# A change to a kernel

A Trainium2 kernel in raw Bass. Each change is traced through the code before it is run; then its result is given, and at the end why.

## The inputs

From the reference program:

~~~python
kernel_name = 'mk_decoder_postln_d1_seqx_r4_1db7b8'
~~~

The reference program's inputs, by name, type and shape:

~~~text
x: float32 [8, 512, 256]
ctx_1024: float32 [8, 512, 256]
L0_attn_Wq: float32 [256, 256]
L0_attn_Wkv: float32 [256, 512]
L0_attn_q_g: float32 [16]
L0_attn_q_b: float32 [16]
L0_attn_k_g: float32 [16]
L0_attn_k_b: float32 [16]
L0_attn_Wwin: float32 [256, 32]
L0_attn_bwin: float32 [32]
L0_attn_Wout: float32 [256, 256]
L0_ffn_router_w: float32 [8, 256]
L0_ffn_expert_w1: float32 [8, 1024, 256]
L0_ffn_expert_w2: float32 [8, 256, 1024]
~~~

## The kernel

This version passes the check below. Parts that the changes do not touch are left out, as marked.

~~~python
from contextlib import ExitStack
import concourse.bass as bass
from concourse import mybir
F32 = mybir.dt.float32
I32 = mybir.dt.int32
U32 = mybir.dt.uint32
BF16 = mybir.dt.bfloat16
F16 = mybir.dt.float16
ALU = mybir.AluOpType
ACT = mybir.ActivationFunctionType
AX = mybir.AxisListType
P = 128
B, L, E = 8, 512, 256
T = B * L
C = E // P
H, D = 16, 16
K = 17
R = K // 2
CHUNK = T // P
ROWS = CHUNK + 2 * R
GROUPS = 4
GROUP = CHUNK // GROUPS
PER = L // CHUNK
PARTS = ((0, 8), (8, 16), (16, 24), (24, 30), (30, 32))
LAG = 14
QKVW = 3 * E + 2 * H
EPS = 1e-5
SCALE = D ** -0.5
PENALTY = 1e4
W0 = (K + 1) // 2
WEIGHT_LOADS = 16 * (4 * C + 5 + 2)
QT = L // P
TILES = T // P
MASKED = 1e10
LOW = 10856
N_EXP, TOP, F = 8, 2, 1024
FB = F // P
EW = C * F
PIECES = CHUNK
PIECE = N_EXP * EW // PIECES
F32_BIAS, F32_MANT = 127, 23
TOP_BITS = 15
X_BITS = 11
SLOTS = TOP * T // P + N_EXP
EXP_BITS = N_EXP.bit_length() - 1
PART = TOP * T // P // 4
AT_IDENT = 0
AT_REACH = AT_IDENT + P
AT_MASK = AT_REACH + K
AT_BELOW = AT_MASK + P
AT_COUNT = AT_BELOW + P
AT_TILE = AT_COUNT + P
AT_ROW = AT_TILE + TOP * TILES
AT_SPILL = AT_ROW + 1
N_CONST = AT_SPILL + 1
# ... lines 56 to 70 left out
def steps(eng, n, body, peeled=2, start=0, unrolled=2):
    first = max(start, peeled)
    for t in range(start, first):
        body(t, t % 2, t // 2)
    if first < n:
        with eng.Fori(first // unrolled, n // unrolled) as i:
            for v in range(unrolled):
                body(unrolled * i + v, v % 2, unrolled // 2 * i + v // 2)
def quads(eng, n, body, peeled=4):
    for t in range(peeled):
        body(t, t % 4, t // 4)
    with eng.Fori(peeled // 4, n // 4) as i:
        for v in range(4):
            body(4 * i + v, v, i)
def past(t, k):
    return not isinstance(t, int) or t >= k
def group(ap, g):
    return ap[:, g * GROUP:(g + 1) * GROUP]
def row(ap, t):
    return ap[:, bass.ds(t, 1)]
def decoder_layer(nc, x, x_steps, ctx, ctx_t, Wq, Wkv, q_g, q_b, k_g, k_b, Wwin, bwin, Wout,
                  router_t, w1_t, w2_t, shape_consts, out):
    stack = ExitStack()
    with stack:
        def sb(name, shape, dt=F32):
            return stack.enter_context(nc.sbuf_tensor(name, shape, dt))
        def sem(name):
            return stack.enter_context(nc.semaphore(name))
        x1_dram = nc.dram_tensor("x1_dram", [T, E], F32, kind="Internal").ap()
# ... lines 100 to 107 left out
        def carve(region, start, *shape):
            n = 1
            for m in shape:
                n *= m
            names = " ".join("abcd"[:len(shape)])
            ap = region[:, start:start + n]
            if len(shape) > 1:
                ap = ap.rearrange(f"p ({names}) -> p {names}", **dict(zip("abcd", shape)))
            return ap
        def next_low(phase, *shape):
            start = low_used.get(phase, 0)
            n = 1
            for m in shape:
                n *= m
            low_used[phase] = start + n
            assert start + n <= LOW, (phase, start + n)
            return carve(low, start, *shape)
# ... lines 125 to 132 left out
        x2_dram = nc.dram_tensor("x2_dram", [T, E], F32, kind="Internal").ap()
# ... lines 134 to 180 left out
        sum_dram = nc.dram_tensor("sum_dram", [T + P, E], F32, kind="Internal").ap()
        sum_group = sum_dram[0:T, :].rearrange("(g l) e -> g l e", l=QT * P)
        out_group = out.rearrange("(g l) e -> g l e", l=QT * P)
        gate_dram = nc.dram_tensor("gate_dram", [TOP * T, 1], F32, kind="Internal").ap()
# ... lines 185 to 210 left out
        q_all = carve(big, 0, CHUNK, E)
# ... lines 212 to 221 left out
        newton = carve(mid, 20 * E, CHUNK, 2 * H)
        w_in = next_low("window", C, QKVW)
        x_step = next_low("window", 2, C, P)
        win = next_low("window", CHUNK, 2 * H)
        gains = next_low("window", 2, D)
        head_sum = next_low("window", 2, 2 * H)
        gate = carve(low, 0, CHUNK, R + 1, H)
        low_used["window"] = CHUNK * (R + 1) * H
        w_out = next_low("window", C, E)
        biases = next_low("window", 2, D)
        sharp = next_low("window", CHUNK, H)
        edge = next_low("window", CHUNK, H)
        stats = next_low("window", CHUNK, 6)
        mean1 = next_low("window", CHUNK)
        rstd1 = next_low("window", CHUNK)
        spread1 = next_low("window", 2, GROUP)
        score = next_low("window", 2, K * H)
        prob = next_low("window", 2, K * H)
        peak = next_low("window", 2, H)
        total = next_low("window", 2, H)
        inv_total = next_low("window", 2, H)
        w_piece = next_low("window", 2, PIECE)
        w_squares = next_low("window", 2, PIECES)
        w_sum = next_low("window", 2)
        mixed_t = next_low("window", 2, C, P)
        tanh_y = next_low("window", 2, E)
        x_res = next_low("window", 2, E)
        y_sb = next_low("window", 2, E)
        bn6 = next_low("window", 2, 6)
        psum = stack.enter_context(nc.psum_tensor("psum", [P, 8, 512], F32))
        q_psum = psum[:, 2:4, 0:E]
        raw = psum[:, 6, 0:K * H]
        last_inv = psum[:, 6, K * H:K * H + H]
        weights_loaded = sem("weights_loaded")
        fills_made = sem("fills_made")
        halo_zeroed = sem("halo_zeroed")
        x_step_loaded = [sem("x_step_loaded0"), sem("x_step_loaded1")]
        qkv_done = sem("qkv_done")
        silu_done = sem("silu_done")
        centred = sem("centred")
        squared = sem("squared")
        var_done = sem("var_done")
        halo_loaded = sem("halo_loaded")
        sig_done = sem("sig_done")
        gained = sem("gained")
        var_eps = sem("var_eps")
# ... lines 268 to 281 left out
        av_ready = sem("av_ready")
        av_used = sem("av_used")
        mixed_copied = sem("mixed_copied")
        y_done = sem("y_done")
        tanh_done = sem("tanh_done")
        x1_last = sem("x1_last")
        norm1_shift = sem("norm1_shift")
        norm1_step = sem("norm1_step")
        last_prob = sem("last_prob")
        last_av_ready = sem("last_av_ready")
        y_parts = sem("y_parts")
        x_res_loaded = [sem("x_res_loaded0"), sem("x_res_loaded1")]
        res_done = sem("res_done")
        res_kept = sem("res_kept")
        moment_step = sem("moment_step")
        mean_added = sem("mean_added")
        var_made = sem("var_made")
        rstd_ready = sem("rstd_ready")
        x1_ready = sem("x1_ready")
        x1_stored = sem("x1_stored")
        prob_made = sem("prob_made")
        head_mean_summed = sem("head_mean_summed")
        silu_y_made = sem("silu_y_made")
        res_summed = sem("res_summed")
        qk_multiplied = sem("qk_multiplied")
# ... lines 307 to 402 left out
            def load_x_step(t, u, i):
                if past(t, 2):
                    sp.wait_ge(qkv_done, t - 1)
                src = x_steps[bass.ds(t, 1)].rearrange("a (c q) p -> q (a c) p", q=P)
                sp.dma_start(x_step[:, u], src).then_inc(x_step_loaded[u], 16)
# ... lines 408 to 419 left out
            def load_x_res(t, u, i):
                if past(t, 1):
                    sp.wait_ge(w_squared, 2 * t)
                for k, w in enumerate((w1_t, w2_t)):
                    parts = w.rearrange("e r c -> (e r c)").rearrange("(n p x) -> n p x", p=P, x=PIECE)
                    sp.dma_start(w_piece[:, k, :], parts[bass.ds(t, 1)].rearrange("a p x -> p (a x)")).then_inc(w_piece_loaded, 16)
                if past(t, 2):
                    sp.wait_ge(res_kept, t - 1)
                sp.dma_start(x_res[:, u, :], x_chunk[:, bass.ds(t, 1), :].rearrange("p a e -> p (a e)")).then_inc(x_res_loaded[u], 16)
# ... lines 429 to 452 left out
            def store_x2(b, u):
                sp.wait_ge(x2_ready, QT * (b + 1))
                sp.dma_start(x2_seq[bass.ds(b, 1)].rearrange("a (t p) e -> p (a t) e", p=P),
                             x2[:, bass.ds(QT * b, QT), :]).then_inc(x2_stored[u], 16)
# ... lines 457 to 466 left out
            def load_sums(g, v):
                if g >= 4:
                    sp.wait_ge(out_ready, QT * (g - 3))
                sp.dma_start(sum3[:, v], sum_group[g].rearrange("(p t) e -> p t e", p=P)).then_inc(y_loaded[v], 16)
# ... lines 471 to 479 left out
            def project(t, u, i):
                pe.wait_ge(x_step_loaded[u], 16 * i + 16)
                if past(t, 2):
                    pe.wait_ge(silu_done, t - 1)
                for c in range(C):
                    nc.tensor.matmul(psum[:, u, :], x_step[:, u, c, :], w_in[:, c, 0:512],
                                     start=(c == 0), stop=(c == C - 1))
                for c in range(C):
                    nc.tensor.matmul(psum[:, 2 + u, 0:QKVW - 512], x_step[:, u, c, :], w_in[:, c, 512:QKVW],
                                     start=(c == 0), stop=False, skip_group_check=True)
                nc.tensor.matmul(psum[:, 2 + u, E:E + 2 * H], ones_row, b_win[:, :],
                                 start=False, stop=True, skip_group_check=True).then_inc(qkv_done, 1)
# ... lines 492 to 517 left out
            def transpose_x1(u, c):
                for t in range(QT):
                    last = nc.tensor.transpose(psum[:, 4 + c, t * P:(t + 1) * P], x1_n[:, u, t, c * P:(c + 1) * P], ident)
                last.then_inc(x1t_done, 1)
# ... lines 522 to 562 left out
            def transpose_x2(b, b_u):
                pe.wait_ge(normed2, QT * (b + 1))
                for c in range(C):
                    for t in range(QT):
                        last = nc.tensor.transpose(psum[:, 6 + c, t * P:(t + 1) * P],
                                                   x1_n[:, b_u, t, c * P:(c + 1) * P], ident)
                last.then_inc(x2t_done, 1)
            def route(b):
                pe.wait_ge(x2t_copied, b + 1)
                for t in range(QT):
                    for c in range(C):
                        last = nc.tensor.matmul(psum[:, 7, t * N_EXP:(t + 1) * N_EXP], x2_t[:, c, t * P:(t + 1) * P],
                                                router_w[:, c, :], start=(c == 0), stop=(c == C - 1))
                last.then_inc(router_done, 1)
# ... lines 577 to 602 left out
            def block_of(w, e, k, at, n):
                return w[:, bass.ds(e, 1), k, at:at + n].rearrange("p a n -> p (a n)")
            def transpose_rows(s, v, i):
                pe.wait_ge(rows_loaded[v], 16 * i + 16)
                for c in range(C):
                    last = nc.tensor.transpose(psum[:, v % 2, c * P:(c + 1) * P], rows[:, v, c * P:(c + 1) * P], ident)
                last.then_inc(rows_t_done, 1)
            def up(u, e, j):
                dst = psum[:, 2 + 2 * u + j // 4, j % 4 * P:(j % 4 + 1) * P]
                for k, (w, x) in enumerate(((w_high, rows_hi), (w_high, rows_lo), (w_low, rows_hi))):
                    for c in range(C):
                        last = nc.tensor.matmul(dst, block_of(w, e, 0, c * F + j * P, P), x[:, u, c * P:(c + 1) * P],
                                                start=(k == 0 and c == 0), stop=(k == 2 and c == C - 1))
                return last
            def down(u, e, j):
                both = w_parts[:, bass.ds(e, 1), 2:4, j * E:(j + 1) * E].rearrange("p a k n -> p (a k) n")
                high = w_parts[:, bass.ds(e, 1), 2:3, j * E:(j + 1) * E].rearrange("p a k n -> p (a k) n")
                nc.tensor.matmul(psum[:, 6 + u, :], hid_hi[:, u, j * P:(j + 1) * P], both, start=(j == 0), stop=False,
                                 skip_group_check=True)
                return nc.tensor.matmul(psum[:, 6 + u, E:2 * E], hid_lo[:, u, j * P:(j + 1) * P], high, start=False,
                                        stop=(j == FB - 1), skip_group_check=True)
# ... lines 624 to 639 left out
            def expert(word, at):
                pair, second = divmod(at, 2)
                return (word >> (EXP_BITS * (second - 2 * pair))) & (N_EXP - 1)
            def load_word(i):
                return pe.value_load(slot_word[0:1, bass.ds(i, 1)], min_val=0, max_val=N_EXP ** 8 - 1)
            def four_lots(i):
                word = load_word(2 * i + 1)
                for v in range(4):
                    s, u = 4 * i + v, v % 2
                    transpose_rows(s, v, i)
                    products(s, u, expert(word, v - 3) if past(s, 1) else None, expert(word, v - 5) if past(s, 3) else None)
# ... lines 651 to 659 left out
        def _(act):
            def square(t, u):
                act.wait_ge(centred, t + 1)
                if past(t, 2):
                    act.wait_ge(var_done, t - 1)
                nc.scalar.activation(sq_qk[:, u, :], cen_qk[:, u, :], ACT.Square).then_inc(squared, 1)
            def silu(t, u, i):
                act.wait_ge(qkv_done, t + 1)
                if past(t, 2):
                    act.wait_ge(centred, t - 1)
                nc.scalar.activation(act_qk[:, u, :], psum[:, u, :], ACT.Silu)
                nc.scalar.activation(row(v_all, t + R), psum[:, 2 + u:3 + u, 0:E], ACT.Silu)
                nc.scalar.activation(row(win, t), psum[:, 2 + u:3 + u, E:E + 2 * H], ACT.Silu).then_inc(silu_done, 1)
                if past(t, 1):
                    square(t - 1, 1 - u)
            def head_roots(g):
                act.wait_ge(var_eps, g + 1)
                nc.scalar.activation(group(head_rstd, g), group(head_var, g), ACT.Sqrt).then_inc(root_done, 1)
# ... lines 678 to 689 left out
            def mixed_out(t, u):
                act.wait_ge(av_used, 2 * t + 2)
                if past(t, 2):
                    act.wait_ge(y_done, t - 1)
                nc.scalar.activation(mixed_t[:, u], psum[:, u:u + 1, 0:C * P].rearrange("p a (c n) -> p (a c) n", n=P),
                                     ACT.Copy).then_inc(mixed_copied, 1)
                act.wait_ge(y_done, t + 1)
                if past(t, 2):
                    act.wait_ge(res_summed, t - 1)
                nc.scalar.activation(tanh_y[:, u, :], psum[:, 4 + u, 0:E], ACT.Tanh, scale=0.5).then_inc(tanh_done, 1)
                nc.scalar.activation(y_sb[:, u, :], psum[:, 4 + u, 0:E], ACT.Copy)
                act.wait_ge(tanh_done, t + 1)
                nc.scalar.activation(tanh_y[:, u, :], tanh_y[:, u, :], ACT.Copy, scale=0.5, bias=0.5).then_inc(y_parts, 1)
            def copy_queries(t, u):
                if past(t, 2):
                    act.wait_ge(qk_multiplied, t - 1)
                nc.scalar.activation(q_psum[:, u:u + 1, :], row(q_all, t), ACT.Copy).then_inc(q_beside, 1)
            def window(t, u, i, more=True):
                act.wait_ge(score_ready, t + 1)
                nc.scalar.activation(score[:, u, :], score[:, u, :], ACT.Exp, scale=SCALE).then_inc(exp_done, 1)
                if more:
                    copy_queries(t + 2, u)
                if past(t, 2):
                    mixed_out(t - 2, u)
                if past(t, 3):
                    keep(t - 3, 1 - u)
                if past(t, LAG):
                    norm1(t - LAG)
                square_weights(t, u, i)
            def square_weights(t, u, i):
                act.wait_ge(w_piece_loaded, 32 * t + 32)
                for k in range(2):
                    nc.scalar.activation(w_piece[:, k, :], w_piece[:, k, :], ACT.Square,
                                         accum_out=w_squares[:, k, bass.ds(t, 1)]).then_inc(w_squared, 1)
            def keep(t, u):
                act.wait_ge(res_done, t + 1)
                nc.scalar.activation(row(q_all, t), x_res[:, u:u + 1, :], ACT.Copy)
                nc.scalar.activation(row(stats, t), bn6[:, u:u + 1, :], ACT.Copy).then_inc(res_kept, 1)
            def norm1(t):
                if not isinstance(t, int) or t % GROUP == 0:
                    act.wait_ge(norm1_shift, t // GROUP + 1)
                nc.scalar.activation(row(q_all, t), row(q_all, t), ACT.Identity, bias=mean1[:, bass.ds(t, 1)],
                                     scale=rstd1[:, bass.ds(t, 1)]).then_inc(x1_ready, 1)
            act.wait_ge(q_ready, GROUPS)
            for t in range(2):
                copy_queries(t, t)
            steps(act, CHUNK - 2, window, LAG)
            for t in range(CHUNK - 2, CHUNK):
                window(t, t % 2, t // 2, more=False)
            for t in range(CHUNK - LAG, PARTS[2][1]):
                norm1(t)
            mixed_out(CHUNK - 2, 0)
            keep(CHUNK - 3, 1)
            mixed_out(CHUNK - 1, 1)
            keep(CHUNK - 2, 0)
            keep(CHUNK - 1, 1)
            def copy_x1t(b):
                for c in range(C):
                    act.wait_ge(x1t_done, 2 * b + c + 1)
                    if past(b, 2):
                        act.wait_ge(router_done, b - 1)
                    nc.scalar.activation(x1_t[:, c, :], psum[:, 4 + c, :], ACT.Copy).then_inc(tok_copied, 1)
            def attend(b, u, i, more=True):
                if past(b, 2):
                    high_part(b - 2, 1)
                def exp(t):
                    act.wait_ge(peak_ready, 2 * b + t // (QT // 2) + 1)
                    if t >= 2:
                        act.wait_ge(pt_done, QT * b + t - 1)
                    elif past(b, 1):
                        act.wait_ge(pt_done, QT * b + t - 1)
                    nc.scalar.activation(probs[:, t % 2, 0:(t + 1) * P], psum[:, t, 0:(t + 1) * P], ACT.Exp,
                                         bias=bias2[:, u, t:t + 1], scale=1.0 / E ** 0.5,
                                         accum_out=row_sum[:, u, t:t + 1]).then_inc(exp2_done, 1)
                def copy(t):
                    act.wait_ge(pt_done, QT * b + t + 1)
                    if t < 2 and past(b, 1):
                        act.wait_ge(router_done, b)
                    if t >= 2:
                        act.wait_ge(av_done, QT * b + t - 1)
                    elif past(b, 1):
                        act.wait_ge(av_done, QT * b + t - 1)
                    nc.scalar.activation(probs_t[:, t % 2, 0:t + 1, :], psum[:, 4 + t % 2, 0:(t + 1) * P].rearrange(
                        "p (k n) -> p k n", n=P), ACT.Copy).then_inc(pt_copied, 1)
                if past(b, 1):
                    keep_x2(b - 1, 1 - u)
# ... lines 776 to 788 left out
            def high_part(e, k):
                act.wait_ge(w_scaled, 1)
                act.wait_ge(w_loaded, 32 * e + 32)
                if k or past(e, 1):
                    act.wait_ge(w_low_made, 2 * e + k)
                nc.scalar.activation(w_high[:, bass.ds(e, 1), k, 0:EW], w_f32[:, bass.ds(e, 1), k, :],
                                     ACT.Copy, scale=w_scale[:, k:k + 1]).then_inc(w_high_made, 1)
            def keep_x2(b, u):
                act.wait_ge(normed2, QT * (b + 1))
                nc.scalar.activation(x2[:, bass.ds(QT * b, QT), :], x1_n[:, u], ACT.Copy).then_inc(x2_ready, QT)
            def x2_transposed(b):
                act.wait_ge(x2t_done, b + 1)
                nc.scalar.activation(x2_t[:, :, :], psum[:, 6:8, :], ACT.Copy).then_inc(x2t_copied, 1)
            act.wait_ge(x1_last, CHUNK - PARTS[3][0])
            copy_x1t(0)
# ... lines 804 to 813 left out
            def lot(s, v, i):
                u = v % 2
                act.wait_ge(rows_t_done, s + 1)
                nc.scalar.activation(rows_hi[:, u, :], psum[:, u, 0:E], ACT.Copy, scale=2.0 ** X_BITS).then_inc(rows_high, 1)
                if past(s, 3):
                    result_beside(s - 3, (v + 1) % 4, i if v == 3 else i - 1)
                if past(s, 1):
                    gelu(s - 1, 1 - u)
            def result_beside(s, v, i):
                u = v % 2
                act.wait_ge(down_done, s + 1)
                act.wait_ge(gate_loaded[v], 16 * i + 16)
                if past(s, 2):
                    act.wait_ge(y_copied, s - 1)
                nc.scalar.activation(y_side[:, u, :], psum[:, 6 + u, E:2 * E], ACT.Identity,
                                     scale=gate_col[:, v, :]).then_inc(y_beside, 1)
            def gelu(s, u):
                act.wait_ge(up_done, s + 1)
                if past(s, 2):
                    act.wait_ge(hid_low, s - 1)
                nc.scalar.activation(hid[:, u, :].rearrange("p (h f) -> p h f", h=2), psum[:, 2 + 2 * u:4 + 2 * u, :], ACT.Gelu,
                                     scale=up_scale).then_inc(gelu_done, 1)
# ... lines 836 to 847 left out
            def norm3(g, u, v):
                if g >= 2:
                    act.wait_ge(out_stored[u], 16 * (g // 2))
                act.wait_ge(shift3_made, g + 1)
                for t in range(QT):
                    nc.scalar.activation(out_rows[:, u, t, :], sum3[:, v, t, :], ACT.Identity, bias=mean3[:, v, t:t + 1],
                                         scale=rstd3[:, v, t:t + 1]).then_inc(out_ready, 1)
                act.wait_ge(out_ready, QT * (g + 1))
                act.dma_start(out_group[g].rearrange("(p t) e -> p t e", p=P),
                              out_rows[:, u]).then_inc(out_stored[u], 16)
# ... lines 858 to 860 left out
        def _(pool):
            def done(ins, signal, count):
                ins.then_inc(signal, 1)
                pool.wait_ge(signal, count)
            nc.gpsimd.memset(k_all[:, 0:R, :], 0.0).then_inc(halo_zeroed, 1)
            nc.gpsimd.memset(k_all[:, R + CHUNK:ROWS, :], 0.0).then_inc(halo_zeroed, 1)
            nc.gpsimd.memset(v_all[:, 0:R, :], 0.0).then_inc(halo_zeroed, 1)
            nc.gpsimd.memset(v_all[:, R + CHUNK:ROWS, :], 0.0).then_inc(halo_zeroed, 1)
            nc.gpsimd.memset(ones_pp[:, :], 1.0).then_inc(fills_made, 1)
            nc.gpsimd.memset(minus_half[:, :], -0.5).then_inc(fills_made, 1)
            pool.wait_ge(fills_made, 2)
            def gain_qk(t, u, i):
                pool.wait_ge(centred, t + 1)
                for m, dst in enumerate((row(q_all, t), row(k_all, t + R))):
                    heads = cen_qk[:, u, m * E:(m + 1) * E].rearrange("p (h d) -> p h d", d=D)
                    nc.gpsimd.tensor_tensor(dst.rearrange("p a (h d) -> p (a h) d", d=D), heads,
                                            gains[:, m:m + 1, :].to_broadcast([P, H, D]), ALU.mult).then_inc(gained, 1)
            pool.wait_ge(weights_loaded, WEIGHT_LOADS)
            def finish_queries(g):
                pool.wait_ge(gained, 2 * GROUP * (g + 1))
                pool.wait_ge(rstd_heads, g + 1)
                part = group(q_all, g).rearrange("p s (h d) -> p s h d", d=D)
                scale = group(head_rstd, g)[:, :, 0:H].unsqueeze(3)
                done(nc.gpsimd.tensor_tensor(part, part, scale.to_broadcast([P, GROUP, H, D]), ALU.mult), q_scaled, g + 1)
                part = group(q_all, g).rearrange("p s (h d) -> p (s h) d", d=D)
                nc.gpsimd.tensor_tensor(part, part, biases[:, 0:1, :].to_broadcast([P, GROUP * H, D]), ALU.add).then_inc(q_ready, 1)
            for g in range(GROUPS):
                steps(pool, (g + 1) * GROUP, gain_qk, 2, g * GROUP)
# ... lines 889 to 892 left out
            def weigh_values(t, u):
                pool.wait_ge(inv_ready, t + 1)
                done(nc.gpsimd.tensor_tensor(prob[:, u, :].rearrange("p (w h) -> p w h", h=H),
                                             score[:, u, :].rearrange("p (w h) -> p w h", h=H),
                                             inv_total[:, u, :].unsqueeze(1).to_broadcast([P, K, H]), ALU.mult), prob_made, t + 1)
                for half, (a, n) in enumerate(((0, W0), (W0, K - W0))):
                    if past(t, 1):
                        pool.wait_ge(av_used, 2 * t + half - 1)
                    values = v_all[:, bass.ds(t + a, n), :].rearrange("p w (h d) -> p (w h) d", d=D)
                    weights = prob[:, u, a * H:(a + n) * H].unsqueeze(2).to_broadcast([P, n * H, D])
                    nc.gpsimd.tensor_tensor(av_prod[half][:, :, :].rearrange("p w (h d) -> p (w h) d", d=D),
                                            values, weights, ALU.mult).then_inc(av_ready, 1)
            def silu_add_x(t, u, i):
                pool.wait_ge(y_parts, t + 1)
                done(nc.gpsimd.tensor_tensor(tanh_y[:, u, :], tanh_y[:, u, :], y_sb[:, u, :], ALU.mult), silu_y_made, t + 1)
                pool.wait_ge(x_res_loaded[u], 16 * i + 16)
                nc.gpsimd.tensor_tensor(x_res[:, u, :], x_res[:, u, :], tanh_y[:, u, :], ALU.add).then_inc(res_summed, 1)
            def window(t, u, i):
                pool.wait_ge(peak_found, t + 1)
                scores = score[:, u, :].rearrange("p (w h) -> p w h", h=H)
                nc.gpsimd.tensor_tensor(scores, scores, peak[:, u, :].unsqueeze(1).to_broadcast([P, K, H]),
                                        ALU.subtract).then_inc(score_ready, 1)
                if past(t, 1):
                    weigh_values(t - 1, 1 - u)
                if past(t, 2):
                    silu_add_x(t - 2, u, i - 1)
            def root(var, n, count):
                pool.wait_ge(var_made, count)
                nc.gpsimd.tensor_tensor(var, var, minus_half[:, 0:n], ALU.pow).then_inc(rstd_ready, 1)
            def norm_part(k):
                a, z = PARTS[k]
                pool.wait_ge(res_kept, z)
                st, mean, rstd, n = stats[:, a:z], mean1[:, a:z], rstd1[:, a:z], 8 * k
                even, between = spread1[:, 0, 0:z - a], spread1[:, 1, 0:z - a]
                nc.gpsimd.tensor_tensor(mean, st[:, :, 1], st[:, :, 4], ALU.subtract).then_inc(norm1_step, 1)
                nc.gpsimd.tensor_tensor(even, st[:, :, 2], st[:, :, 5], ALU.add).then_inc(norm1_step, 1)
                pool.wait_ge(norm1_step, n + 2)
                nc.gpsimd.tensor_tensor(between, mean, mean, ALU.mult).then_inc(norm1_step, 1)
                nc.gpsimd.tensor_scalar(even, even, 1.0 / E, EPS, ALU.mult, ALU.add).then_inc(norm1_step, 1)
                pool.wait_ge(norm1_step, n + 4)
                nc.gpsimd.tensor_tensor(mean, st[:, :, 1], st[:, :, 4], ALU.add).then_inc(norm1_step, 1)
                nc.gpsimd.tensor_scalar(between, between, 0.25, None, ALU.mult).then_inc(norm1_step, 1)
                pool.wait_ge(norm1_step, n + 6)
                nc.gpsimd.tensor_scalar(mean, mean, -0.5, None, ALU.mult)
                nc.gpsimd.tensor_tensor(rstd, even, between, ALU.add).then_inc(norm1_step, 1)
                pool.wait_ge(norm1_step, n + 7)
                nc.gpsimd.tensor_tensor(rstd, rstd, minus_half[:, 0:z - a], ALU.pow).then_inc(norm1_step, 1)
                pool.wait_ge(norm1_step, n + 8)
                nc.gpsimd.tensor_tensor(mean, mean, rstd, ALU.mult).then_inc(norm1_shift, 1)
            for k in range(3):
                steps(pool, PARTS[k][1] + 4, window, 6, PARTS[k - 1][1] + 4 if k else 0)
                norm_part(k)
            steps(pool, CHUNK, window, 6, PARTS[2][1] + 4)
            norm_part(3)
            silu_add_x(CHUNK - 2, 0, CHUNK // 2 - 1)
            silu_add_x(CHUNK - 1, 1, CHUNK // 2 - 1)
            norm_part(4)
            for b in range(B):
                root(rstd2[:, b % 2, :], QT, b + 1)
            for i in range(TOP * TILES // PART):
                pool.wait_ge(slot_hits, i + 1)
# ... lines 954 to 960 left out
            def fetch_rows(s, v):
                if s >= 4:
                    pool.wait_ge(rows_t_done, s - 3)
                nc.gpsimd.indirect_dma_start(rows[:, v, :], None, x2_dram, bass.IndirectOffsetOnAxis(slot_src[:, s:s + 1], 0)
                                             ).then_inc(rows_loaded[v], 16)
            def fetch_gates(s, v):
                if s >= 4:
                    pool.wait_ge(y_copied, s - 3)
                else:
                    pool.wait_ge(f_tables_stored, 48)
                nc.gpsimd.indirect_dma_start(gate_col[:, v, :], None, gate_dram, bass.IndirectOffsetOnAxis(slot_pair[:, s:s + 1], 0)
                                             ).then_inc(gate_loaded[v], 16)
            def send(s, v):
                pool.wait_ge(y_copied, s + 1)
                if s:
                    pool.wait_ge(y_added, 16 * s)
                nc.gpsimd.indirect_dma_start(sum_dram, bass.IndirectOffsetOnAxis(slot_dst[:, s:s + 1], 0), y_rows[:, v, :], None,
                                             compute_op=ALU.add).then_inc(y_added, 16)
# ... lines 979 to 988 left out
        def _(dve):
            def done(ins, signal, count):
                ins.then_inc(signal, 1)
                dve.wait_ge(signal, count)
            def moments(st, mean, var, count):
                done(nc.vector.tensor_tensor(mean, st[:, :, 1], st[:, :, 4], ALU.subtract), moment_step, 4 * count + 1)
                done(nc.vector.tensor_tensor(var, mean, mean, ALU.mult), moment_step, 4 * count + 2)
                nc.vector.tensor_tensor(mean, st[:, :, 1], st[:, :, 4], ALU.add).then_inc(mean_added, 1)
                done(nc.vector.tensor_scalar(var, var, 0.25, EPS, ALU.mult, ALU.add), moment_step, 4 * count + 3)
                done(nc.vector.scalar_tensor_tensor(var, st[:, :, 2], 1.0 / E, var, ALU.mult, ALU.add), moment_step, 4 * count + 4)
                dve.wait_ge(mean_added, count + 1)
                nc.vector.tensor_scalar(mean, mean, 0.5, None, ALU.mult)
                nc.vector.scalar_tensor_tensor(var, st[:, :, 5], 1.0 / E, var, ALU.mult, ALU.add).then_inc(var_made, 1)
            def variance(t, u):
                dve.wait_ge(squared, t + 1).then_inc(dve_waited, 1)
                nc.vector.tensor_reduce(row(head_var, t).rearrange("p a x -> p (a x)"),
                                        sq_qk[:, u, :].rearrange("p (x d) -> p x d", d=D),
                                        op=ALU.add, axis=AX.X).then_inc(var_done, 1)
            def centre(t, u, i):
                dve.wait_ge(silu_done, t + 1)
                heads = act_qk[:, u, :].rearrange("p (x d) -> p x d", d=D)
                done(nc.vector.tensor_reduce(head_sum[:, u, :], heads, op=ALU.add, axis=AX.X), head_mean_summed, t + 1)
                if past(t, 2):
                    dve.wait_ge(gained, 2 * t - 2)
                nc.vector.scalar_tensor_tensor(cen_qk[:, u, :].rearrange("p (x d) -> p x d", d=D),
                                               head_sum[:, u, :].unsqueeze(2).to_broadcast([P, 2 * H, D]), -1.0 / D, heads,
                                               ALU.mult, ALU.add).then_inc(centred, 1)
                if past(t, 1):
                    variance(t - 1, 1 - u)
            dve.wait_ge(weights_loaded, WEIGHT_LOADS)
            def finish_keys(g):
                dve.wait_ge(var_done, (g + 1) * GROUP)
                var, rstd, part = group(head_var, g), group(head_rstd, g), group(newton, g)
                nc.vector.tensor_scalar(var, var, 1.0 / D, EPS, ALU.mult, ALU.add).then_inc(var_eps, 1)
                dve.wait_ge(root_done, g + 1)
                done(nc.vector.reciprocal(rstd, rstd), newton_step, 4 * g + 1)
# ... lines 1025 to 1027 left out
                done(nc.vector.tensor_tensor(rstd, rstd, part, ALU.mult), rstd_heads, g + 1)
                dve.wait_ge(gained, 2 * GROUP * (g + 1))
                of_group = group(k_all[:, R:R + CHUNK, :], g)
                keys = of_group.rearrange("p s (h d) -> p s h d", d=D)
                done(nc.vector.tensor_tensor(keys, keys, rstd[:, :, H:2 * H].unsqueeze(3).to_broadcast([P, GROUP, H, D]),
                                             ALU.mult), k_scaled, g + 1)
                keys = of_group.rearrange("p s (h d) -> p (s h) d", d=D)
                nc.vector.tensor_tensor(keys, keys, biases[:, 1:2, :].to_broadcast([P, GROUP * H, D]), ALU.add).then_inc(k_ready, 1)
            for g in range(GROUPS):
                steps(dve, (g + 1) * GROUP, centre, 4, g * GROUP)
# ... lines 1038 to 1046 left out
            for half in range(2):
                part = slice(half * CHUNK // 2, (half + 1) * CHUNK // 2)
                for r in range(R + 1):
                    nc.vector.scalar_tensor_tensor(gate[:, part, r, :], sharp[:, part, :], float(r), edge[:, part, :], ALU.mult,
                                                   ALU.subtract).then_inc(gate_args, 1)
                dve.wait_ge(gate_args, (half + 1) * (R + 1)).then_inc(gate_arg, 1)
            dve.wait_ge(q_ready, GROUPS)
            dve.wait_ge(gate_done, 1)
            def window(t, u, i):
                dve.wait_ge(q_beside, t + 1)
                queries = q_psum[:, u:u + 1, :].to_broadcast([P, K, E])
                nc.vector.tensor_tensor(qk_prod[:, :].rearrange("p (w c) -> p w c", c=E), queries,
                                        k_all[:, bass.ds(t, K), :], ALU.mult).then_inc(qk_multiplied, 1)
                if past(t, 1):
                    sum_up(t - 1, 1 - u)
                dve.wait_ge(qk_multiplied, t + 1)
                nc.vector.tensor_reduce(raw, qk_prod[:, :].rearrange("p (x d) -> p x d", d=D),
                                        op=ALU.add, axis=AX.X).then_inc(qk_summed, 1)
                if past(t, 1):
                    invert(t - 1, 1 - u)
                by_offset = score[:, u, :].rearrange("p (w h) -> p w h", h=H)
                raw_by_offset = raw.rearrange("p (w h) -> p w h", h=H)
                gates = row(gate, t).rearrange("p a r h -> p (a r) h")
                dve.wait_ge(qk_summed, t + 1)
                if past(t, 2):
                    dve.wait_ge(prob_made, t - 1)
                nc.vector.scalar_tensor_tensor(by_offset[:, R:, :], gates, -PENALTY / SCALE, raw_by_offset[:, R:, :],
                                               ALU.mult, ALU.add).then_inc(penalised, 1)
                nc.vector.scalar_tensor_tensor(by_offset[:, R - 1::-1, :], gates[:, 1:, :], -PENALTY / SCALE,
                                               raw_by_offset[:, R - 1::-1, :], ALU.mult, ALU.add).then_inc(penalised, 1)
                dve.wait_ge(penalised, 2 * t + 2)
                nc.vector.tensor_reduce(peak[:, u, :], score[:, u, :].rearrange("p (w h) -> p h w", h=H), op=ALU.max,
                                        axis=AX.X).then_inc(peak_found, 1)
                if past(t, 3):
                    take_stats(t - 3, 1 - u)
            def sum_up(t, u):
                dve.wait_ge(exp_done, t + 1)
                nc.vector.tensor_reduce(total[:, u, :], score[:, u, :].rearrange("p (w h) -> p h w", h=H), op=ALU.add,
                                        axis=AX.X).then_inc(total_found, 1)
            def invert(t, u):
                dve.wait_ge(total_found, t + 1)
                nc.vector.reciprocal(inv_total[:, u, :], total[:, u, :]).then_inc(inv_ready, 1)
            def take_stats(t, u):
                dve.wait_ge(res_summed, t + 1)
                if past(t, 2):
                    dve.wait_ge(res_kept, t - 1)
                nc.vector.bn_stats(bn6[:, u, :], x_res[:, u, :]).then_inc(res_done, 1)
            dve.wait_ge(halo_loaded, 16 * 4 * B)
            for g in range(GROUPS):
                if g == GROUPS // 2:
                    dve.wait_ge(gate_done, 2)
                steps(dve, (g + 1) * GROUP, window, 8, g * GROUP, 4)
            sum_up(CHUNK - 1, 1)
            dve.wait_ge(total_found, CHUNK)
            done(nc.vector.reciprocal(last_inv, total[:, 1, :]), last_prob, 1)
            done(nc.vector.tensor_tensor(raw.rearrange("p (w h) -> p w h", h=H), score[:, 1, :].rearrange("p (w h) -> p w h", h=H),
                                         last_inv.unsqueeze(1).to_broadcast([P, K, H]), ALU.mult), last_prob, 2)
            for half, (a, n) in enumerate(((0, W0), (W0, K - W0))):
                values = v_all[:, CHUNK - 1 + a:CHUNK - 1 + a + n, :].rearrange("p w (h d) -> p (w h) d", d=D)
                weights = raw[:, a * H:(a + n) * H].unsqueeze(2).to_broadcast([P, n * H, D])
                nc.vector.tensor_tensor(av_last[half].rearrange("p w (h d) -> p (w h) d", d=D), values, weights,
                                        ALU.mult).then_inc(last_av_ready, 1)
            def norm_rows(part):
                a, z = PARTS[part]
                dve.wait_ge(norm1_shift, part + 1)
                for t in range(a, z):
                    nc.vector.tensor_scalar(q_all[:, t, :], q_all[:, t, :], rstd1[:, t:t + 1], mean1[:, t:t + 1], ALU.mult,
                                            ALU.add).then_inc(x1_last, 1)
            take_stats(CHUNK - 3, 1)
            take_stats(CHUNK - 2, 0)
            norm_rows(3)
            take_stats(CHUNK - 1, 1)
            dve.wait_ge(w_squared, 2 * CHUNK).then_inc(dve_waited, 1)
            nc.vector.tensor_reduce(w_sum[:, :], w_squares[:, :, :], op=ALU.add, axis=AX.X).then_inc(w_summed, 1)
            norm_rows(4)
            dve.wait_ge(w_total, 1)
            done(nc.vector.tensor_copy(w_sum[:, :], psum[:, 0, 0:2]), w_exps, 1)
            done(nc.vector.tensor_scalar(w_exp, w_sum[:, :].bitcast(I32), F32_MANT, None, ALU.logical_shift_right), w_exps, 2)
            done(nc.vector.tensor_scalar(w_exp, w_exp, F32_BIAS + 2, None, ALU.add), w_exps, 3)
            done(nc.vector.tensor_scalar(w_exp, w_exp, 1, None, ALU.logical_shift_right), w_exps, 4)
            hid_bits = TOP_BITS - (E.bit_length() - 1) // 2
            for col, k, sign, add in ((0, 0, -1, 2 * F32_BIAS + TOP_BITS), (1, 1, -1, 2 * F32_BIAS + TOP_BITS),
                                      (2, 0, 1, -X_BITS - TOP_BITS), (3, 0, -1, 2 * F32_BIAS + hid_bits),
                                      (4, 0, 1, -hid_bits), (5, 1, 1, -TOP_BITS)):
# ... lines 1131 to 1133 left out
            def attend(b, u, i, more=True):
                def mask(t):
                    dve.wait_ge(s_done, QT * b + t + 1)
                    diag = psum[:, t, t * P:(t + 1) * P]
                    nc.vector.tensor_tensor(diag, diag, consts[:, AT_MASK:AT_MASK + P], ALU.add).then_inc(masked, 1)
                def find_peak(t):
                    dve.wait_ge(masked, QT * b + t + 1)
                    nc.vector.tensor_reduce(top_peak[:, u, t:t + 1], psum[:, t, 0:(t + 1) * P], op=ALU.max,
                                            axis=AX.X).then_inc(peak_found2, 1)
                def scale_peaks(half):
                    part = slice(half * QT // 2, (half + 1) * QT // 2)
                    dve.wait_ge(peak_found2, QT * b + part.stop)
                    nc.vector.tensor_scalar(bias2[:, u, part], top_peak[:, u, part], -1.0 / E ** 0.5, None,
                                            ALU.mult).then_inc(peak_ready, 1)
# ... lines 1148 to 1164 left out
                for t in range(QT):
# ... lines 1166 to 1169 left out
                    dve.wait_ge(sum2_done, QT * b + t + 1)
                    nc.vector.bn_stats(stats2[:, u, t, :], x1_n[:, u, t, :]).then_inc(stats2_done, 1)
                dve.wait_ge(stats2_done, QT * (b + 1))
                moments(stats2[:, u], mean2[:, u, :], rstd2[:, u, :], b)
            def low_part(e, k):
                dve.wait_ge(w_high_made, 2 * e + k + 1)
                nc.vector.scalar_tensor_tensor(w_low[:, bass.ds(e, 1), k, 0:EW], w_f32[:, bass.ds(e, 1), k, :], w_scale[:, k:k + 1],
                                               w_high[:, bass.ds(e, 1), k, 0:EW], ALU.mult, ALU.subtract).then_inc(w_low_made, 1)
            def norm2(b, u):
                dve.wait_ge(rstd_ready, b + 1)
                for t in range(QT):
                    nc.vector.tensor_scalar(x1_n[:, u, t, :], x1_n[:, u, t, :], mean2[:, u, t:t + 1], rstd2[:, u, t:t + 1],
                                            ALU.subtract, ALU.mult).then_inc(normed2, 1)
            def choose(b, u):
                dve.wait_ge(router_done, b + 1)
# ... lines 1185 to 1222 left out
            def lots_done(ins):
                nonlocal n_lots
                n_lots += 1
                done(ins, lots_step, n_lots)
# ... lines 1227 to 1283 left out
            def slot_done(ins):
                nonlocal n_slot
                n_slot += 1
                done(ins, slot_step, n_slot)
# ... lines 1288 to 1296 left out
            def lot(s, v, i):
                u = v % 2
                dve.wait_ge(rows_high, s + 1)
                nc.vector.scalar_tensor_tensor(rows_lo[:, u, :], psum[:, u, 0:E], 2.0 ** X_BITS, rows_hi[:, u, :], ALU.mult,
                                               ALU.subtract).then_inc(rows_low, 1)
                if past(s, 3):
                    result_out(s - 3, (v + 1) % 4, i if v == 3 else i - 1)
                if past(s, 1):
                    split_hidden(s - 1, 1 - u)
            def split_hidden(s, u):
                dve.wait_ge(gelu_done, s + 1)
                if past(s, 2):
                    dve.wait_ge(down_done, s - 1)
                done(nc.vector.tensor_scalar(hid_hi[:, u, :], hid[:, u, :], hid_scale, None, ALU.mult), hid_high, s + 1)
                nc.vector.scalar_tensor_tensor(hid_lo[:, u, :], hid[:, u, :], hid_scale, hid_hi[:, u, :], ALU.mult,
                                               ALU.subtract).then_inc(hid_low, 1)
            def result_out(s, v, i):
                dve.wait_ge(down_done, s + 1)
                if past(s, 4):
                    dve.wait_ge(y_added, 16 * (s - 3))
                dve.wait_ge(gate_loaded[v], 16 * i + 16)
                dve.wait_ge(y_beside, s + 1)
                nc.vector.scalar_tensor_tensor(y_rows[:, v, :], psum[:, 6 + v % 2, 0:E], gate_col[:, v, :], y_side[:, v % 2, :],
                                               ALU.mult, ALU.add).then_inc(y_copied, 1)
# ... lines 1321 to 1326 left out
            def finish(g, u, v):
                dve.wait_ge(y_loaded[v], 16 * (g // 4) + 16)
                for t in range(QT):
                    nc.vector.bn_stats(stats3[:, u, t, :], sum3[:, v, t, :]).then_inc(stats3_done, 1)
                if g:
                    shift3(g - 1, (g - 1) % 4)
                dve.wait_ge(stats3_done, QT * (g + 1))
                if g >= 4:
                    dve.wait_ge(out_ready, QT * (g - 3))
                moments(stats3[:, u], mean3[:, v, :], rstd3[:, v, :], B + g)
            def shift3(g, v):
                dve.wait_ge(rstd_ready, B + g + 1)
                nc.vector.scalar_tensor_tensor(mean3[:, v, :], mean3[:, v, :], -1.0, rstd3[:, v, :], ALU.mult,
                                               ALU.mult).then_inc(shift3_made, 1)
# ... lines 1341 to 1343 left out
def kernel(x, ctx_1024, L0_attn_Wq, L0_attn_Wkv, L0_attn_q_g, L0_attn_q_b, L0_attn_k_g, L0_attn_k_b, L0_attn_Wwin,
# ... lines 1345 to 1365 left out
    aps = {n: nc.dram_tensor(n, a.shape, mybir.dt.from_np(a.dtype), kind="ExternalInput").ap() for n, a in arrays.items()}
    out = nc.dram_tensor("out", (T, E), F32, kind="ExternalOutput").ap()
# ... lines 1368 to 1371 left out
~~~

## The check

Each version is built for the chip and then run in the instruction-level simulator with its race detector on. The run must end, and the outputs must be finite and agree with the reference within bounds. A version can fail by a data race, a semaphore race, a deadlock, NaN or inf, wrong values, a read of memory that it has not written, or a refusal by the build. The simulator fills memory that was never written with NaN and refuses most reads of bytes that still belong to an earlier tile. The race detector takes semaphore waits and drains, with what follows from them, as order. Queue order serves between TensorE's matmuls and transposes, except in the row-tile case below; on another engine it does not order a compute instruction's write after an earlier compute instruction's read, whatever the distance. It also counts as data races, when nothing orders them, two engines on one PSUM bank and 32-partition quadrant, reads included; two matmuls from different row tiles of one tiling mode into one bank and quadrant; and two Pool instructions in which different Q7 cores both read or both write the same 16 partitions, the cores being counted from each operand's start partition. A wait on an engine's compute instruction covers its earlier compute instructions. Most reads of SBUF or PSUM bytes last written under another tensor's name are refused, padding included.

## Change 1, to the kernel above

~~~diff
--- before.py
+++ after.py
@@ -231,10 +231,11 @@
         biases = next_low("window", 2, D)
         sharp = next_low("window", CHUNK, H)
         edge = next_low("window", CHUNK, H)
-        stats = next_low("window", CHUNK, 6)
+        res_sum = next_low("window", CHUNK)
+        neg_mean = next_low("window", CHUNK)
+        res_spread = next_low("window", CHUNK)
         mean1 = next_low("window", CHUNK)
         rstd1 = next_low("window", CHUNK)
-        spread1 = next_low("window", 2, GROUP)
         score = next_low("window", 2, K * H)
         prob = next_low("window", 2, K * H)
         peak = next_low("window", 2, H)
@@ -247,11 +248,11 @@
         tanh_y = next_low("window", 2, E)
         x_res = next_low("window", 2, E)
         y_sb = next_low("window", 2, E)
-        bn6 = next_low("window", 2, 6)
         psum = stack.enter_context(nc.psum_tensor("psum", [P, 8, 512], F32))
         q_psum = psum[:, 2:4, 0:E]
         raw = psum[:, 6, 0:K * H]
         last_inv = psum[:, 6, K * H:K * H + H]
+        squares_beside = psum[:, 7, 0:E]
         weights_loaded = sem("weights_loaded")
         fills_made = sem("fills_made")
         halo_zeroed = sem("halo_zeroed")
@@ -291,7 +292,8 @@
         last_av_ready = sem("last_av_ready")
         y_parts = sem("y_parts")
         x_res_loaded = [sem("x_res_loaded0"), sem("x_res_loaded1")]
-        res_done = sem("res_done")
+        res_mean_made = sem("res_mean_made")
+        res_squared = sem("res_squared")
         res_kept = sem("res_kept")
         moment_step = sem("moment_step")
         mean_added = sem("mean_added")
@@ -713,8 +715,12 @@
                     mixed_out(t - 2, u)
                 if past(t, 3):
                     keep(t - 3, 1 - u)
+                if past(t, 4):
+                    take_mean(t - 4)
                 if past(t, LAG):
                     norm1(t - LAG)
+                if past(t, 4):
+                    take_spread(t - 4)
                 square_weights(t, u, i)
             def square_weights(t, u, i):
                 act.wait_ge(w_piece_loaded, 32 * t + 32)
@@ -722,9 +728,20 @@
                     nc.scalar.activation(w_piece[:, k, :], w_piece[:, k, :], ACT.Square,
                                          accum_out=w_squares[:, k, bass.ds(t, 1)]).then_inc(w_squared, 1)
             def keep(t, u):
-                act.wait_ge(res_done, t + 1)
-                nc.scalar.activation(row(q_all, t), x_res[:, u:u + 1, :], ACT.Copy)
-                nc.scalar.activation(row(stats, t), bn6[:, u:u + 1, :], ACT.Copy).then_inc(res_kept, 1)
+                act.wait_ge(res_summed, t + 1)
+                nc.scalar.activation(row(q_all, t), x_res[:, u:u + 1, :], ACT.Copy,
+                                     accum_out=res_sum[:, bass.ds(t, 1)]).then_inc(res_kept, 1)
+            def take_mean(t):
+                act.wait_ge(res_kept, t + 1)
+                nc.scalar.activation(neg_mean[:, bass.ds(t, 1)], res_sum[:, bass.ds(t, 1)], ACT.Copy,
+                                     scale=-1.0 / E).then_inc(res_mean_made, 1)
+            def take_spread(t):
+                act.wait_ge(res_mean_made, t + 1)
+                if past(t, 1):
+                    act.wait_ge(res_squared, t)
+                nc.scalar.activation(squares_beside, q_all[:, bass.ds(t, 1), :].rearrange("p a e -> p (a e)"), ACT.Square,
+                                     bias=neg_mean[:, bass.ds(t, 1)],
+                                     accum_out=res_spread[:, bass.ds(t, 1)]).then_inc(res_squared, 1)
             def norm1(t):
                 if not isinstance(t, int) or t % GROUP == 0:
                     act.wait_ge(norm1_shift, t // GROUP + 1)
@@ -738,11 +755,19 @@
                 window(t, t % 2, t // 2, more=False)
             for t in range(CHUNK - LAG, PARTS[2][1]):
                 norm1(t)
+            keep(CHUNK - 3, 1)
+            take_mean(CHUNK - 4)
             mixed_out(CHUNK - 2, 0)
-            keep(CHUNK - 3, 1)
+            take_spread(CHUNK - 4)
+            take_mean(CHUNK - 3)
+            take_spread(CHUNK - 3)
             mixed_out(CHUNK - 1, 1)
             keep(CHUNK - 2, 0)
+            take_mean(CHUNK - 2)
+            take_spread(CHUNK - 2)
             keep(CHUNK - 1, 1)
+            take_mean(CHUNK - 1)
+            take_spread(CHUNK - 1)
             def copy_x1t(b):
                 for c in range(C):
                     act.wait_ge(x1t_done, 2 * b + c + 1)
@@ -921,24 +946,13 @@
                 nc.gpsimd.tensor_tensor(var, var, minus_half[:, 0:n], ALU.pow).then_inc(rstd_ready, 1)
             def norm_part(k):
                 a, z = PARTS[k]
-                pool.wait_ge(res_kept, z)
-                st, mean, rstd, n = stats[:, a:z], mean1[:, a:z], rstd1[:, a:z], 8 * k
-                even, between = spread1[:, 0, 0:z - a], spread1[:, 1, 0:z - a]
-                nc.gpsimd.tensor_tensor(mean, st[:, :, 1], st[:, :, 4], ALU.subtract).then_inc(norm1_step, 1)
-                nc.gpsimd.tensor_tensor(even, st[:, :, 2], st[:, :, 5], ALU.add).then_inc(norm1_step, 1)
-                pool.wait_ge(norm1_step, n + 2)
-                nc.gpsimd.tensor_tensor(between, mean, mean, ALU.mult).then_inc(norm1_step, 1)
-                nc.gpsimd.tensor_scalar(even, even, 1.0 / E, EPS, ALU.mult, ALU.add).then_inc(norm1_step, 1)
-                pool.wait_ge(norm1_step, n + 4)
-                nc.gpsimd.tensor_tensor(mean, st[:, :, 1], st[:, :, 4], ALU.add).then_inc(norm1_step, 1)
-                nc.gpsimd.tensor_scalar(between, between, 0.25, None, ALU.mult).then_inc(norm1_step, 1)
-                pool.wait_ge(norm1_step, n + 6)
-                nc.gpsimd.tensor_scalar(mean, mean, -0.5, None, ALU.mult)
-                nc.gpsimd.tensor_tensor(rstd, even, between, ALU.add).then_inc(norm1_step, 1)
-                pool.wait_ge(norm1_step, n + 7)
+                pool.wait_ge(res_squared, z)
+                rstd = rstd1[:, a:z]
+                nc.gpsimd.tensor_scalar(rstd, res_spread[:, a:z], 1.0 / E, EPS, ALU.mult, ALU.add).then_inc(norm1_step, 1)
+                pool.wait_ge(norm1_step, 2 * k + 1)
                 nc.gpsimd.tensor_tensor(rstd, rstd, minus_half[:, 0:z - a], ALU.pow).then_inc(norm1_step, 1)
-                pool.wait_ge(norm1_step, n + 8)
-                nc.gpsimd.tensor_tensor(mean, mean, rstd, ALU.mult).then_inc(norm1_shift, 1)
+                pool.wait_ge(norm1_step, 2 * k + 2)
+                nc.gpsimd.tensor_tensor(mean1[:, a:z], neg_mean[:, a:z], rstd, ALU.mult).then_inc(norm1_shift, 1)
             for k in range(3):
                 steps(pool, PARTS[k][1] + 4, window, 6, PARTS[k - 1][1] + 4 if k else 0)
                 norm_part(k)
@@ -1077,8 +1091,6 @@
                 dve.wait_ge(penalised, 2 * t + 2)
                 nc.vector.tensor_reduce(peak[:, u, :], score[:, u, :].rearrange("p (w h) -> p h w", h=H), op=ALU.max,
                                         axis=AX.X).then_inc(peak_found, 1)
-                if past(t, 3):
-                    take_stats(t - 3, 1 - u)
             def sum_up(t, u):
                 dve.wait_ge(exp_done, t + 1)
                 nc.vector.tensor_reduce(total[:, u, :], score[:, u, :].rearrange("p (w h) -> p h w", h=H), op=ALU.add,
@@ -1086,11 +1098,6 @@
             def invert(t, u):
                 dve.wait_ge(total_found, t + 1)
                 nc.vector.reciprocal(inv_total[:, u, :], total[:, u, :]).then_inc(inv_ready, 1)
-            def take_stats(t, u):
-                dve.wait_ge(res_summed, t + 1)
-                if past(t, 2):
-                    dve.wait_ge(res_kept, t - 1)
-                nc.vector.bn_stats(bn6[:, u, :], x_res[:, u, :]).then_inc(res_done, 1)
             dve.wait_ge(halo_loaded, 16 * 4 * B)
             for g in range(GROUPS):
                 if g == GROUPS // 2:
@@ -1112,10 +1119,7 @@
                 for t in range(a, z):
                     nc.vector.tensor_scalar(q_all[:, t, :], q_all[:, t, :], rstd1[:, t:t + 1], mean1[:, t:t + 1], ALU.mult,
                                             ALU.add).then_inc(x1_last, 1)
-            take_stats(CHUNK - 3, 1)
-            take_stats(CHUNK - 2, 0)
             norm_rows(3)
-            take_stats(CHUNK - 1, 1)
             dve.wait_ge(w_squared, 2 * CHUNK).then_inc(dve_waited, 1)
             nc.vector.tensor_reduce(w_sum[:, :], w_squares[:, :, :], op=ALU.add, axis=AX.X).then_inc(w_summed, 1)
             norm_rows(4)
~~~

### Trace

1. Diff in order.
   - `low` layout: `stats`, `spread1`, `bn6` go; `res_sum`, `neg_mean`, `res_spread` ([P, 32] each) come.
   - New view `squares_beside = psum[:, 7, 0:E]`.
   - Semaphore `res_done` goes; `res_mean_made` and `res_squared` come.
   - ACT `window` gains `take_mean(t - 4)` and `take_spread(t - 4)`.
   - `keep` waits on `res_summed` and sums with `accum_out`.
   - The ACT tail is reordered.
   - Pool `norm_part` becomes three instructions, with `norm1_step` counted 2 per part.
   - DVE loses `take_stats` in the window and in the tail.

2. Layout. Removed: 192 + 16 + 12 = 220 words; added: 96. The region shrinks, so the `LOW` assertion holds. Everything from `mean1` to `y_sb` moves down by 112 words. All are views of `low`, so no name changes. Other phases' carvings of `low` are among the left-out lines and are not guessed at.

3. Arithmetic. `keep` gives sum(x); `take_mean` gives -sum/256; `take_spread` sums (x + neg_mean)^2. Pool makes spread/256 + EPS, raises it to -0.5, and sets `mean1` = neg_mean * rstd. `norm1` computes x * rstd1 + mean1, which is (x - mean) * rstd. The old form also left -mean * rstd in `mean1`. The formula agrees.

4. Operands. `Copy` with immediate scale already occurs on `tanh_y`; `Square` takes a [P, 1] fp32 bias. The Trainium skill's ScalarE page says scale, bias and the accumulator output go with any function, with the input and output in SBUF or PSUM. The PSUM output is fp32, 256 words, inside bank 7. `accum_out` at a `bass.ds` column has the form of `w_squares`. In `keep` the output is [P, 1, E] and the input matches; the sum runs over 256 elements. Legal as printed.

5. Does ACT read its own results too early? `take_mean(t)` waits `res_kept >= t + 1`, raised by `keep(t)`. `take_spread(t)` waits `res_mean_made >= t + 1`, which covers the bias and the `q_all` row. The rewrite of `squares_beside` waits `res_squared >= t`. For t = 0 there is no earlier spread. At window 4: `keep(1)`, `take_mean(0)` waits 1, `take_spread(0)` waits 1. At window 14: `keep(11)`, `take_mean(10)` waits 11, `norm1(0)`, `take_spread(10)` waits `res_mean_made` 11 and `res_squared` 10. At window 31: `keep(28)`, `take_mean(27)`, `take_spread(27)` waits 28 and 27. All are met by earlier increments of the same engine.

6. Does bank 7 collide? Printed window-phase banks: 0 and 1 for `mixed_out`, 2 and 3 for `q_psum`, 4 and 5 for y, 6 for `raw` and `last_inv`. Projection used 0 to 3. The first printed later use of bank 7 is `transpose_x2`, after `normed2`; that lies behind x1, which needs `norm_part(4)` and its wait `res_squared` 32. `mix` and `attend` are partly left out; no printed line puts another engine on bank 7 during the spreads.

7. Is `q_all` overwritten while `take_spread` reads it? `norm1(0)` waits `norm1_shift` 1, which Pool raises after `res_squared` 8, so rows 0..7 have been read. DVE `norm_rows(3)` waits shift 4, behind `res_squared` 30, and `norm_rows(4)` waits shift 5, behind 32. Ordered.

8. `x_res` reuse. The old readers were DVE `bn_stats` and ACT. Only `keep` reads it now, and SP waits `res_kept >= t - 1` for load t, which is `keep(t - 2)` of the same slot. Pool's in-place add into `x_res` precedes `keep` through `res_summed`. Closed.

9. Pool `norm_part`. Part k waits `res_squared >= z`, which covers `res_spread` and, through `take_spread`'s own wait, `neg_mean`. First result: 2k + 1; pow: 2k + 2; k = 4 gives 9 and 10. Each dependent instruction waits on its predecessor. All operands start at partition 0, so the core mapping agrees. The three results per part land in columns a:z, disjoint between parts.

10. Deadlock in the loop? Pool finishes windows 0..11, then waits `res_squared` 8, raised by `take_spread(7)` in ACT window 11. That needs `score_ready` 12 (Pool window 11), y_parts from ACT itself, and `keep(8)` with `res_summed` 9 (Pool window 10). Met. Part 1 waits 16 after window 19, where ACT runs `take_spread(15)`; part 2 waits 24 after window 27, where ACT runs `take_spread(23)`. `norm1(8)` at window 22 and `norm1(16)` at window 30 follow these.

11. Deadlock in the tail? Pool ends window 31 with `silu_add_x(29)`, needing `y_parts` 30 from ACT window 31. It then stops in `norm_part(3)` for `res_squared` 30. ACT: `keep(29)` has `res_summed` 30; `mixed_out(30)` needs `y_done` and `res_summed` 29; `take_spread(28)`, `take_mean(29)`, `take_spread(29)` bring 30. None needs `res_summed` 31. Pool then runs `silu_add_x(30)` and `(31)`; the loads of `x_res` 30 and 31 need `res_kept` 29 and 30, already there. `mixed_out(31)` needs `res_summed` 30. `keep(30)` and `keep(31)` follow, and spread 31 releases part 4. No cycle.

12. Which DVE waits went with `take_stats`? `res_summed >= t + 1` and `res_kept`.
   - `score[u]`: still covered by `prob_made >= t - 1`.
   - `peak[u]`: `exp_done >= t` in `sum_up(t - 1)` follows Pool's subtraction of t - 1, hence of t - 2.
   - `inv_total[u]`: `invert(t - 1)` rewrites the slot read by `weigh_values(t - 3)`; window t - 1 waited `prob_made >= t - 2`.
   - After the loop, `sum_up(31)` waits `exp_done` 32, which follows Pool window 30 entire, including `silu_add_x(28)`, and ACT window 30. The knowledge formerly had from `take_stats(28)` remains.

13. `w_total`. The old `take_stats(31)` stood before the `w_sum` reduce. PE's sum lands in `psum[:, 0, 0:2]`; could ACT still read bank 0 in `mixed_out(30)`? The reduce follows `norm_rows(3)`, hence `norm1_shift` 4, hence `res_squared` 30 from `take_spread(29)`, which ACT issues after `mixed_out(30)`; a wait on an engine's compute instruction covers its earlier compute instructions. `mixed_out(31)` reads bank 1, and its y is in bank 5. The reduce itself waits `w_squared` 64. The matmul's place is left out; the bank-0 question closes either way.

14. Semaphore races. `res_kept`, `res_mean_made` and `res_squared` are each raised by ACT alone, and `norm1_step` by Pool alone, with each increment fixed in program order. No wait can be met by a rival increment.

15. Weighing. No printed line yields a fault. The riskiest new access is the spread's scratch write in bank 7 with its read of `q_all`; `res_squared >= t` on ACT and `pool.wait_ge(res_squared, z)` close it. What remains is unseen use of bank 7 or of shifted `low` addresses. The forecast is a pass.

Verdict before the run: it passes the check (chance of passing: 83 in 100).

### Result

The version passed the check. It also gave the right result on a Trainium2 chip.

## Why change 1 passed

A near version deadlocked:

~~~text
DeadlockException: Deadlock detected!
simulate(): machine quiescent with 17 timeline(s) still parked — deadlock:
  core 0 I-187: parked on SemWait { wait: SyncWait { sync_type: semaphore, id: 133, ant_name: Some("x1_last"), wait_mode: sem_ge_imm, wait_value: Some(6), wait_reg: None }, receive_overhead_ns: 0 }
  core 0 I-6128: parked on SemWait { wait: SyncWait { sync_type: semaphore, id: 153, ant_name: Some("res_summed"), wait_mode: sem_ge_imm, wait_value: Some(31), wait_reg: None }, receive_overhead_ns: 8 }
[cut]
~~~

From that version to this one:

~~~diff
--- before.py
+++ after.py
@@ -761,8 +761,8 @@
             take_spread(CHUNK - 4)
             take_mean(CHUNK - 3)
+            take_spread(CHUNK - 3)
+            mixed_out(CHUNK - 1, 1)
             keep(CHUNK - 2, 0)
-            take_spread(CHUNK - 3)
             take_mean(CHUNK - 2)
-            mixed_out(CHUNK - 1, 1)
             take_spread(CHUNK - 2)
             keep(CHUNK - 1, 1)
~~~

The fragile place is the ACT tail, where ACT and Pool feed each other. Pool runs `norm_part(3)` before `silu_add_x(CHUNK - 2, 0, ...)`, and that part waits `pool.wait_ge(res_squared, z)` with z = 30. The thirtieth increment comes from `take_spread(29)`. `keep(30)` waits `res_summed` 31, which only `silu_add_x(30)` supplies.

So `take_spread(CHUNK - 3)` must precede `keep(CHUNK - 2, 0)` on ACT. Here it does: spreads 28 and 29 bring `res_squared` to 30, Pool leaves `norm_part(3)`, and `res_summed` reaches 31 and then 32.

The near version issued `keep(CHUNK - 2, 0)` first. With spread 29 behind it, `res_squared` stops at 29, Pool cannot reach `silu_add_x(30)`, and ACT waits for ever. The message shows a wait on `res_summed` for 31, the value `keep(30)` asks for; likely that instruction. The parked wait on `x1_last` for 6 fits as a consequence: `norm_rows(3)` makes six increments, for rows 24 to 29, only after `norm_part(3)`. Its waiter is left out. The deciding rule, that instructions behind a blocked wait on an engine cannot supply what the wait needs, follows from the code's waits and fits the message.

The trace in hindsight. The forecast was right. Step 11 decided it: it brings `res_squared` to 30 before `keep(30)` and notes "None needs `res_summed` 31", the very order the near version breaks.

Step 2 is false in "Everything from `mean1` to `y_sb` moves down by 112 words": `mean1` and `rstd1` move by 192 - 96 = 96; only `score` to `y_sb` move by 112.

Steps 2, 6 and 13 touched left-out lines: other phases' carvings of `low`, unseen use of bank 7, and the place of the `w_total` matmul. The pass settles these doubts for the checker; the correct chip result was reported separately.

To carry over. When a tail of straight-line calls is reordered between two engines that feed each other, list for each blocking wait the increment it needs, and check that no engine has placed the call that leads to that increment behind its own wait.
